# A change to a kernel

A Trainium2 kernel in raw Bass. Each change is traced through the code before it is run; then its result is given, and at the end why.

## The inputs

From the reference program:

~~~python
kernel_name = 'mk_decoder_preln_d1_seqx_r2_84d666'
~~~

The reference program's inputs, by name, type and shape:

~~~text
x: float32 [16, 100, 512]
ctx_1024: float32 [16, 722, 512]
L0_attn_WQ: float32 [512, 2048]
L0_attn_bQ: float32 [2048]
L0_attn_WK: float32 [512, 512]
L0_attn_bK: float32 [512]
L0_attn_WV: float32 [512, 2048]
L0_attn_bV: float32 [2048]
L0_attn_WO: float32 [512, 512]
L0_attn_bO: float32 [512]
L0_attn_sink_scalars: float32 [64]
L0_attn_v_nulls: float32 [64, 32]
L0_xattn_Wq: float32 [512, 512]
L0_xattn_bq: float32 [512]
L0_xattn_Wk: float32 [512, 512]
L0_xattn_bk: float32 [512]
L0_xattn_Wv: float32 [512, 512]
L0_xattn_bv: float32 [512]
L0_xattn_Wo: float32 [512, 512]
L0_xattn_bo: float32 [512]
L0_ffn_w_freq_real: float32 [512, 512]
L0_ffn_w_freq_imag: float32 [512, 512]
L0_ffn_bias: float32 [512]
~~~

## The kernel

This version passes the check below. Parts that the changes do not touch are left out, as marked.

~~~python
from contextlib import ExitStack
import numpy as np
import concourse.bass as bass
import concourse.mybir as mybir
F32 = mybir.dt.float32
F32R = mybir.dt.float32r
ALU = mybir.AluOpType
ACT = mybir.ActivationFunctionType
AX = mybir.AxisListType
B, T, D, KV = 16, 100, 512, 722
DH, NH, NBR = 32, 16, 4
CC = D // 128
# ... lines 13 to 21 left out
class At:
    def __init__(self, const, reg=None, factor=1):
        self.const, self.reg, self.factor = const, reg, factor
    def next(self, n=1):
        return At(self.const + n, self.reg, self.factor)
    def count(self, per, k):
        n = self.const * per + k
        return n if self.reg is None else self.reg * (self.factor * per) + n
def need(eng, sem, value):
    if not isinstance(value, int) or value > 0:
        eng.wait_ge(sem, value)
def settle(eng):
    eng.nop(nofuse=True)
class Order:
    def __init__(self, eng, sem):
        self.eng, self.sem, self.n = eng, sem, 0
# ... lines 38 to 41 left out
    def after(self, n):
# ... lines 43 to 48 left out
def split3(pe, out, ah, al, bh, bl, start, stop):
    pe.matmul(out, ah, bh, start=start, stop=False)
    pe.matmul(out, ah, bl, start=False, stop=False)
    return pe.matmul(out, al, bh, start=False, stop=stop)
# ... lines 53 to 56 left out
FOLDS = ("pp", "mp", "pm", "mm")
EVEN, BETWEEN, ODD = slice(0, D // 2 + 1), slice(1, D // 2), slice(D // 2 + 1, D)
class Early:
    def __init__(self, nc, A, ctx):
        self.signs_in, self.w_in = (ctx.enter_context(nc.semaphore(n)) for n in ("early_signs_in", "early_w_in"))
        self.fold_in = [ctx.enter_context(nc.semaphore(f"early_fold_in{c}")) for c in range(CC)]
        with ExitStack() as below:
            sb = lambda n, s: below.enter_context(nc.sbuf_tensor("early_" + n, s, F32))
# ... lines 65 to 68 left out
    def load(self, sp):
        A = self.A
        sp.dma_start(self.signs[:, :, :, :], A["fold_signs"]).then_inc(self.signs_in, 16)
        for c in range(CC):
            rows = slice(128 * c, 128 * c + 128)
# ... lines 74 to 79 left out
def self_program(nc, A, early, x1_dram, y3_dram):
    NQ = NL * D
# ... lines 82 to 88 left out
    SV = 2
    with ExitStack() as ctx:
        sb = lambda n, s, d=F32: ctx.enter_context(nc.sbuf_tensor("sa_" + n, s, d))
        ps = lambda n, s: ctx.enter_context(nc.psum_tensor("sa_" + n, s, F32))
        sem = lambda n: ctx.enter_context(nc.semaphore("sa_" + n))
# ... lines 94 to 112 left out
        V = sb("V", [T + 1, NL, D])
        pick = sb("pick", [T + 1, 64 + DH])
        rden, rb = sb("rden", [128, T]), sb("rb", [128, NL, CC * T])
        ctxT = rb[:, 0, :].rearrange("p (c q) -> p c q", c=CC)
# ... lines 117 to 132 left out
        s_mm, e_ready, masked = sem("s_mm"), sem("e_ready"), sem("masked")
# ... lines 134 to 165 left out
        def spread(c, k):
            at = DH * k + c
# ... lines 168 to 214 left out
        def _(pool):
# ... lines 216 to 226 left out
            def nulls():
                pool.wait_ge(setup_in, 16 * len(SETUP))
                pool.drain()
                for n in range(NL):
                    pool.tensor_tensor(V[0:1, n, :], V[0:1, n, :], null_bias[n], ALU.subtract).then_inc(null_values, 1)
# ... lines 232 to 237 left out
            def body(b, cur, prev, nxt, far):
# ... lines 239 to 283 left out
                if far:
                    pool.wait_ge(var_ready, b.next(2).count(1, 1))
# ... lines 286 to 289 left out
        def _(act):
            def highs(units):
                for u in units:
                    _, _, high, _, c, to = UNITS[u]
                    act.wait_ge(staged[u % RING], 16 * (u // RING + 1))
                    act.activation(high[:, c, to], stage[u % RING], ACT.Copy).then_inc(hi_made, 1)
# ... lines 296 to 309 left out
            def body(b, cur, prev, nxt, far):
                bn = b.next()
                def value(br):
                    act.wait_ge(v_mm, b.count(NL, br + 1))
                    act.activation(V[0:T, br, :], pp[0:T, v_bank(br), :], ACT.Copy).then_inc(v_ready, 1)
# ... lines 315 to 320 left out
                if prev:
                    need(act, y_mm, b.count(1, -1))
                    for n in range(NL):
                        act.wait_ge(rb_mm, b.count(HK * NL, HK * (n + 1 - NL)))
                        act.activation(rb[:, n, :], rb_bank[n], ACT.Copy).then_inc(rb_ready, 1)
                if nxt and not cur:
                    highs(range(CC))
                for g in range(QC // 4):
                    if cur and g == 1:
                        value(2)
                    if cur:
                        act.wait_ge(hT_mm, b.count(QC // 4, g + 1))
                        act.activation(qkTh[:, 4 * g:4 * g + 4, :], heads(pp[:, hT_bank(g), 0:4 * T], 4),
                                       ACT.Copy).then_inc(hT_hi, 1)
                    if nxt and g == 1:
                        act.wait_ge(xT_mm, bn.count(1, 1))
                        act.activation(xTh[:, :, :], heads(pt[:, 0:CC * T], CC), ACT.Copy).then_inc(xT_hi, 1)
                if nxt and not cur:
                    highs(range(CC, 3 * CC))
                for g in range(QB + 1):
                    if nxt and not cur and 0 < g < QB:
                        highs(range((g + 1) * CC + CC, (g + 2) * CC + CC))
                    if cur and g < NH // 4:
                        for h in range(4 * g, 4 * g + 4):
                            act.wait_ge(s_mm, b.count(NH, h + 1))
# ... lines 346 to 356 left out
        def _(dve):
            order = Order(dve, dve_order)
            then = lambda ins: order.after(order.mark(ins))
            def lows(units):
                for u in units:
                    _, _, high, low, c, to = UNITS[u]
                    dve.wait_ge(hi_made, u + 1)
                    dve.tensor_tensor(low[:, c, to], stage[u % RING], high[:, c, to].bitcast(F32),
                                      ALU.subtract).then_inc(lo_made, 1)
# ... lines 366 to 384 left out
            def body(b, cur, prev, nxt, far):
# ... lines 386 to 404 left out
                def normalised(n):
                    need(dve, xT_mm, n)
                    dve.wait_ge(rstd_ready, n + 1)
                    dve.tensor_scalar(xn[:, :], xin[:, :], mv[:, 0:1], rstd[:, :],
                                      ALU.subtract, ALU.mult).then_inc(xn_ready, 1)
                def low(g):
                    dve.wait_ge(hT_hi, b.count(QC // 4, g + 1))
                    dve.tensor_tensor(qkTl[:, 4 * g:4 * g + 4, :], heads(pp[:, hT_bank(g), 0:4 * T], 4),
                                      qkTh[:, 4 * g:4 * g + 4, :].bitcast(F32), ALU.subtract).then_inc(hT_lo, 1)
# ... lines 414 to 425 left out
                def turned():
# ... lines 427 to 429 left out
                    dve.tensor_tensor(xTl[:, :, :], xT[:, :, :], xTh[:, :, :].bitcast(F32), ALU.subtract).then_inc(xT_lo, 1)
                def summed():
                    at = bn.const if bn.reg is None else bn.reg + bn.const
                    dve.tensor_reduce(xsum[:, :, bass.ds(at, 1)], xT[:, :, :], AX.X, ALU.add).then_inc(sum_ready, 1)
# ... lines 434 to 524 left out
        def _(pe):
# ... lines 526 to 535 left out
            def body(b, cur, prev, nxt, far):
# ... lines 537 to 549 left out
                if prev:
# ... lines 551 to 554 left out
                    for n in range(NL):
                        for g in range(CC):
                            for k in range(HK):
                                rows = slice(DH * k, DH * k + DH)
# ... lines 559 to 592 left out
                for n in range(QB):
                    if cur:
                        for h in range(4 * n, 4 * n + 4):
# ... lines 596 to 599 left out
                            rows, g = slice(DH * (h % 4), DH * (h % 4) + DH), h // 4
                            q = lambda t: t[rows, g:NL * 4:4, :]
                            k = lambda t: t[rows, NL * 4 + g, :]
                            split3(pe, heads(pq[0:T, h % 4, 0:NL * T], NL), k(qkTh), k(qkTl), q(qkTh), q(qkTl),
                                   True, True).then_inc(s_mm, 1)
                    if nxt:
# ... lines 606 to 611 left out
                        cols = slice(D * n, D * n + D)
# ... lines 613 to 616 left out
                if cur and not nxt:
                    pe.wait_ge(sum_ready, B)
                    pe.wait_ge(x1_ready, b.count(1, 0))
                    for o in range(CC):
                        for c in range(CC):
                            at = NQ - SV * D + 128 * o
# ... lines 623 to 654 left out
class Tile:
    REST = 4 * T - 3 * 128
    def __init__(self, i):
        self.i = i
        self.rest = i == 12
# ... lines 660 to 673 left out
def cross_program(nc, A, early, x1_dram, y3_dram, out_dram):
    NT = 13
    TILES = [Tile(i) for i in range(NT)]
    STEPS = [TILES[2 * s:2 * s + 2] for s in range(7)]
    RUN = [(b, s) for b in range(B) for s in range(7 - b % 2)]
# ... lines 679 to 683 left out
    SPLIT = 150
    RING, SLOTS = 4, 6
    SLICES = [(half, kind, n) for half in range(2) for kind, n in
              [("K", g) for g in range(4)] + [("V", 3 * half + k) for k in range(3)]]
# ... lines 688 to 694 stand in the diff
    with ExitStack() as ctx:
        sb = lambda n, s, d=F32: ctx.enter_context(nc.sbuf_tensor("ca_" + n, s, d))
        ps = lambda n, s: ctx.enter_context(nc.psum_tensor("ca_" + n, s, F32))
        sem = lambda n: ctx.enter_context(nc.semaphore("ca_" + n))
        chunks = lambda t, n: t.rearrange("p (c d) -> p c d", c=n)
        KH, K32, KL, V = [None, None], [None, None], [None, None], [None, None]
        def own(p):
            KH[p] = sb(f"KH{p}", [128, CC, KV], F32R)
            with ExitStack() as below:
                K32[p] = below.enter_context(nc.sbuf_tensor(f"ca_K32{p}", [128, CC, KV], F32))
            KL[p] = sb(f"KL{p}", [128, CC, KV], F32R)
# ... lines 706 to 709 left out
        S = [sb(f"S{r}", [128, KV]) for r in range(SLOTS)]
# ... lines 711 to 720 left out
        minus_half, minus_one = sb("minus_half", [T, 1]), sb("minus_one", [128, 1])
        raw = sb("raw", [128, 2, 2, HALF])
# ... lines 723 to 729 stand in the diff
        NR = sb("NR", [128, 2, PAIR])
        second_rest = sb("second_rest", [128, 4 * REST])[3 * DH:128, :]
        ctxT = sb("ctxT", [128, CC, T])
        xin, x2 = (sb(n, [T, D]) for n in ("xin", "x2"))
        total, squares, away, rstd, center = (sb(n, [T, 1]) for n in ("total", "squares", "away", "rstd", "center"))
        xT, qT = sb("xT", [128, CC, T]), sb("qT", [128, CC, T])
        with ExitStack() as below:
            acc = below.enter_context(nc.psum_tensor("ca_acc", [128, 2 * CC, 512], F32))
        pS, pT = ps("pS", [128, 1024]), ps("pT", [128, 1024])
        pO, pF, pX = ps("pO", [128, 512]), ps("pF", [128, 2, 512]), ps("pX", [128, 512])
        scores = pS[:, SPLIT:SPLIT + KV]
# ... lines 741 to 745 left out
        zeroed, bias_mm, bias_ready = sem("zeroed"), sem("bias_mm"), sem("bias_ready")
# ... lines 747 to 750 left out
        kv_mm, kv_out, k_hi, k_lo = sem("kv_mm"), sem("kv_out"), sem("k_hi"), sem("k_lo")
        total1_ready, mean1_ready, squares1_ready, rstd1_ready, xn1_ready, x1T_mm, x1T_ready = (
            sem(n) for n in ("total1_ready", "mean1_ready", "squares1_ready", "rstd1_ready", "xn1_ready", "x1T_mm",
                             "x1T_ready"))
# ... lines 755 to 761 stand in the diff
        picked, f_ready, z_ready, rz_ready, p_ready = (sem(n) for n in ("picked", "f_ready", "z_ready", "rz_ready", "p_ready"))
        pt_mm, pt_ready, o_mm, o_kept, ot_ready = (
# ... lines 764 to 773 left out
        def position(b, i):
            return 12 * b.const + (b.const + 1) // 2 + i
        assert all(position(At(b), i) == n for n, (b, i) in enumerate(PLACE))
        def step_of(b, t):
            return RUN.index((b.const, t.i // 2))
        def ring(b, t):
            return 2 * (step_of(b, t) % 2) + t.i % 2
        def slot(b, t):
            return 2 * (step_of(b, t) % 3) + t.i % 2
        def last_user(b, t, place):
            for n in range(position(b, t.i) - 1, -1, -1):
                ob, oi = PLACE[n]
                if place(At(ob), TILES[oi]) == place(b, t):
                    return n, At(ob), TILES[oi]
# ... lines 788 to 795 stand in the diff
            return 24 * b.const + (b.const + 1) // 2 + n
        def each_batch(eng, body):
            body(At(-1), 1, tiles=False, prev=False, nxt=True)
            body(At(0), 0, tiles=True, prev=False, nxt=True)
            for n in range(1, B - 1):
                body(At(n), n % 2, tiles=True, prev=True, nxt=True)
            body(At(B - 1), 1, tiles=True, prev=True, nxt=False)
            body(At(B), 0, tiles=False, prev=True, nxt=False)
        def batch_of(dram, b, n):
            i = b.const + n if b.reg is None else b.reg * b.factor + (b.const + n)
            return dram[bass.ds(i, 1)].rearrange("o t d -> (o t) d")
        def tiles_at(s, b, par, tiles, prev, nxt):
            if tiles and s == 6 and b.const % 2:
                return [], [], [], [], []
            at = RUN.index((b.const, s)) if tiles else (s - 7 if b.const < 0 else len(RUN) + s)
# ... lines 811 to 865 left out
        @block.gpsimd
        def _(pool):
# ... lines 868 to 875 stand in the diff
            order.finish()
            def key_low(bn, pn, n):
# ... lines 878 to 881 left out
                pool.tensor_tensor(KL[pn][:, g, k0:k0 + kn], K32[pn][:, g, k0:k0 + kn],
                                   KH[pn][:, g, k0:k0 + kn].bitcast(F32), ALU.subtract).then_inc(k_lo, 1)
            def context_low(bn, piece):
                kn, cs = HALVES[piece // 2][1], slice(2 * (piece % 2), 2 * (piece % 2) + 2)
# ... lines 886 to 888 left out
                pool.tensor_tensor(cL[:, cs, 0:kn], raw[:, piece % 2, :, 0:kn], cH[:, cs, 0:kn].bitcast(F32),
                                   ALU.subtract).then_inc(ctx_lo, 1)
            def shifts(tb, tp, t):
                r = ring(tb, t)
                pool.wait_ge(peaked, done(tb, t.i))
                pool.tensor_scalar(shift[:, r:r + 1], top[r][:, 0:1], -SCALE, None,
                                   ALU.mult).then_inc(shift_ready, 1)
            def weights(tb, tp, t):
                r, k = ring(tb, t), slot(tb, t)
                pool.wait_ge(e_ready, done(tb, t.i))
                pool.wait_ge(f_ready, done(tb, t.i))
                pool.tensor_tensor(S[k][:, :], S[k][:, :], W[r][:, :], ALU.subtract).then_inc(p_ready, 1)
            def inverse(tb, tp, t):
# ... lines 902 to 905 left out
                pool.wait_ge(z_ready, done(tb, t.i))
# ... lines 907 to 909 left out
            def scales(sem):
                order.after(order.mark(pool.tensor_scalar(rstd[:, :], squares[:, :], 1.0 / D, LN_EPS, ALU.mult, ALU.add)))
                order.after(order.mark(pool.tensor_tensor(rstd[:, :], rstd[:, :], minus_half[:, :], ALU.pow)))
                pool.tensor_tensor(center[:, :], away[:, :], rstd[:, :], ALU.mult).then_inc(sem, 1)
            def place_output(tb, tp, t):
                n = group_of(t)
                if n is None or t.rest:
                    return
                if n == 0:
                    need(pool, y_mm, tb.count(1, 0))
                pool.wait_ge(o_kept, kept(tb, n + 1))
                pool.tensor_tensor(ctxT[:, n, :], NR[:, 0, 0:T], NR[:, 1, 0:T], ALU.mult).then_inc(ot_ready, 1)
            def query_low(bn):
# ... lines 923 to 940 stand in the diff
                    cur, last, old, coming, older = tiles_at(s, b, par, tiles, prev, nxt)
                    first, second = (slices(s, part, b, par, tiles, nxt) for part in range(2))
# ... lines 943 to 951 left out
                        weights(*x)
                    for x in last:
# ... lines 954 to 962 stand in the diff
                    if s == 0 and nxt:
                        pool.wait_ge(squares1_ready, bn.count(1, 1))
                        scales(rstd1_ready)
                    if s == 3 and prev:
                        pool.wait_ge(squares2_ready, b.count(1, 0))
                        scales(rstd2_ready)
# ... lines 969 to 977 stand in the diff
                    if s == 1 and prev:
                        pool.wait_ge(bias_ready, 1)
# ... lines 980 to 984 left out
        def _(pe):
# ... lines 986 to 1000 left out
            pe.wait_ge(zeroed, 5)
            pe.wait_ge(w_lo, len(WSPLIT))
            def project(bn, pn, n):
# ... lines 1004 to 1009 left out
                for c in range(CC):
                    if kind == "K":
                        cols = slice(128 * k, 128 * k + 128)
                        last = split3(pe, pF[:, n % 2, 0:kn], WkH[:, c, cols], WkL[:, c, cols],
                                      cH[:, c, 0:kn], cL[:, c, 0:kn], c == 0, c == CC - 1)
                    else:
                        keys = slice(KEY0[k] - k0, KEY0[k] - k0 + 128)
                        last = split3(pe, pF[:, n % 2, :], cH[:, c, keys], cL[:, c, keys],
                                      WvH[:, c, :], WvL[:, c, :], c == 0, c == CC - 1)
                last.then_inc(kv_mm, 1)
            def transposed(x, sem):
                for c in range(CC):
                    last = pe.transpose(pX[:, T * c:T * c + T], x[:, 128 * c:128 * c + 128], ident[0:T, 0:T])
# ... lines 1023 to 1050 stand in the diff
                need(pe, pt_ready, done(tb, t.i) - 1)
                for k in range(KC):
                    last = pe.transpose(pT[:, 128 * k:128 * k + 128],
                                        S[slot(tb, t)][:, KEY0[k]:KEY0[k] + 128], ident[:, :])
                last.then_inc(pt_mm, 1)
            def rest_values(tb, tp, t):
                r = slot(tb, t)
                pe.wait_ge(pt_ready, done(tb, t.i))
                pe.wait_ge(rz_ready, done(tb, t.i))
                pe.wait_ge(o_kept, kept(tb, GROUPS - 1))
                pe.wait_ge(kv_out, tb.next().count(NSL, NSL))
                pe.matmul(pO[3 * DH:128, DEN:DEN + PAIR], rZ[:, r:r + 1].broadcast_to((128, DH)), ident[:, :],
# ... lines 1063 to 1069 stand in the diff
                                             PT[0][:, k, at:at + REST], start=k == 0, stop=k == KC - 1)
                last.then_inc(o_mm, 1)
            def strip_order(sizes):
                at, order = {}, []
                for n, (strip, columns) in enumerate(sizes):
                    for k in range(KC):
                        order.append((at.get(strip, 0), n, k))
                        at[strip] = at.get(strip, 0) + columns
                return [(n, k) for _, n, k in sorted(order)]
            def values(one, two):
                blocks = []
                for tb, tp, t in (one, two):
                    if t.i == 0:
                        pe.wait_ge(kv_out, tb.count(NSL, NSL))
                    blocks += [(tb, tp, t, x) for x in t.blocks()]
                tb, tp, t = one
                need(pe, o_kept, kept(tb, sum(x.t == 2 for x in TILES[:t.i])))
                tb, tp, t = two
                pe.wait_ge(pt_ready, done(tb, t.i))
                pe.wait_ge(rz_ready, done(tb, t.i))
                for tb, tp, t, (_, cols, to, g, q) in blocks:
                    r, at = slot(tb, t), T * (g % 2)
                    pe.matmul(pO[to:to + DH, DEN + at + q.start:DEN + at + q.stop],
                              rZ[:, r:r + 1].broadcast_to((128, DH)), ident[:, cols], start=True, stop=True)
                for n, k in strip_order([(x[2], x[4].stop - x[4].start) for _, _, _, x in blocks]):
                    tb, tp, t, (_, cols, to, g, q) = blocks[n]
                    at = T * (g % 2)
                    last = pe.matmul(pO[to:to + DH, NUM + at + q.start:NUM + at + q.stop],
                                     V[tp][:, k, 128 * g + to:128 * g + to + DH], PT[t.i % 2][:, k, cols],
                                     start=k == 0, stop=k == KC - 1)
                    if k == KC - 1:
                        last.then_inc(o_mm, 1)
            def body(b, par, tiles, prev, nxt):
                bn = b.next()
                for s in range(7):
                    cur, last, old, coming, older = tiles_at(s, b, par, tiles, prev, nxt)
                    if old:
# ... lines 1107 to 1120 stand in the diff
                        rest_values(*old[0])
                    if s == 1 and nxt:
                        if b.const == 1:
                            pe.wait_ge(bias_ready, 1)
                        pe.wait_ge(xn1_ready, bn.count(1, 1))
# ... lines 1126 to 1131 stand in the diff
                        pe.wait_ge(q_ready, bn.count(CC, CC))
                        for c in range(CC):
# ... lines 1134 to 1136 left out
                    if s == 2 and prev:
                        if nxt:
                            pe.wait_ge(q_ready, bn.count(CC, CC))
# ... lines 1140 to 1144 left out
                    for x in slices(s, 1, b, par, tiles, nxt):
                        project(*x)
                    if s == 1 and nxt:
# ... lines 1148 to 1151 left out
                                                start=c == 0, stop=c == CC - 1)
                        ins.then_inc(q_mm, 1)
# ... lines 1154 to 1162 stand in the diff
        def _(act):
            act.wait_ge(early.w_in, 16 * len(WSPLIT))
            for u, (wh, _, c) in enumerate(WSPLIT):
                act.activation(wh[:, c, :], early.staged[u][:, :], ACT.Copy).then_inc(w_hi, 1)
            for c in range(CC):
                act.wait_ge(spread_mm, c + 1)
                act.activation(spread[:, c, :], acc[:, CC + c, :], ACT.Copy).then_inc(spread_ready, 1)
            act.wait_ge(setup_in, 16 * len(SETUP))
            act.wait_ge(w_lo, len(WSPLIT))
            act.wait_ge(zeroed, 5)
            def context_high(bn, piece):
# ... lines 1174 to 1178 left out
                act.activation(high[:, cs, 0:kn], raw[:, piece % 2, :, 0:kn], ACT.Copy).then_inc(ctx_hi, 1)
            def keep(bn, pn, n):
                half, kind, k = slice_of(bn, n)
                act.wait_ge(kv_mm, bn.count(NSL, n + 1))
                if kind == "V":
                    scale = tail_keys[:, 0:1] if k == KC - 1 else 1.0
                    act.activation(V[pn][:, k, :], pF[:, n % 2, :], ACT.Copy, scale=scale).then_inc(kv_out, 1)
# ... lines 1186 to 1190 left out
                act.activation(KH[pn][:, k, k0:k0 + kn], whole, ACT.Copy).then_inc(k_hi, 1)
            def exps_left(tb, tp, t):
                r = ring(tb, t)
                act.wait_ge(picked, done(tb, t.i))
                act.wait_ge(shift_ready, done(tb, t.i))
                act.activation(W[r][:, :], W[r][:, :], ACT.Exp, bias=shift[:, r:r + 1],
                               scale=SCALE).then_inc(f_ready, 1)
                need(act, rz_ready, last_user(tb, t, ring)[0] + 1)
                act.activation(top[r][:, :], top[r][:, :], ACT.Exp, bias=shift[:, r:r + 1],
                               scale=SCALE, accum_out=Z[:, r:r + 1]).then_inc(z_ready, 1)
            def exps(tb, tp, t):
                r, k = ring(tb, t), slot(tb, t)
                act.wait_ge(removed, done(tb, t.i))
                act.wait_ge(shift_ready, done(tb, t.i))
                act.activation(S[k][:, :], S[k][:, :], ACT.Exp, bias=shift[:, r:r + 1],
# ... lines 1206 to 1218 stand in the diff
                act.activation(PT[t.i % 2][:, :, :], chunks(pT[:, 0:KC * 128], KC), ACT.Copy).then_inc(pt_ready, 1)
            def keep_output(tb, tp, t):
# ... lines 1221 to 1223 left out
                need(act, ot_ready, tb.count(GROUPS, n))
                if n == 0 and tb.const % 2:
                    act.wait_ge(second_ready, (tb.const + 1) // 2)
                act.wait_ge(o_mm, parts_done(tb, t))
                if t.rest:
                    src, out = chunks(pO[3 * DH:128, 0:4 * T], 2)[:, :, 0:PAIR], NR[3 * DH:128, :, :]
# ... lines 1230 to 1232 left out
                act.activation(out, src, ACT.Copy).then_inc(o_kept, 1)
            def high_query(bn, after):
                need(act, s_mm, after)
                act.wait_ge(q_ready, bn.count(CC, CC))
# ... lines 1237 to 1246 stand in the diff
                need(act, out_ready, bn.count(1, -2))
                act.activation(pX[0:T, :], xin[:, :], ACT.Copy, accum_out=total[:, 0:1]).then_inc(total1_ready, 1)
# ... lines 1249 to 1255 left out
            def body(b, par, tiles, prev, nxt):
                bn, pn = b.next(), 1 - par
                for s in range(7):
                    cur, last, old, coming, older = tiles_at(s, b, par, tiles, prev, nxt)
                    if s == 0 and tiles and nxt:
                        first_total(bn)
                    if old:
                        keep_weights_T(*old[0])
                    for x in older:
                        if not x[2].rest:
# ... lines 1266 to 1276 stand in the diff
                    if s == 3 and prev:
# ... lines 1278 to 1287 stand in the diff
                        keep_output(*old[0])
                    if s == 1 and nxt:
                        act.wait_ge(x1T_mm, bn.count(1, 1))
# ... lines 1291 to 1303 stand in the diff
                        act.activation(ctxT[3 * DH:128, :, T - REST:T], chunks(second_rest, 4), ACT.Copy).then_inc(ot_ready, 1)
                    if s == 4 and prev:
# ... lines 1306 to 1319 left out
                    if s == 0 and not tiles and nxt:
                        for c in range(CC):
                            act.wait_ge(M_mm, c + 1)
                            act.activation(M[:, c, :], acc[:, c, :], ACT.Copy, scale=1.0 / D).then_inc(M_ready, 1)
                    for x in slices(s, 1, b, par, tiles, nxt):
                        keep(*x)
                    if s == 2 and prev:
                        act.wait_ge(y_mm, b.count(1, 0))
                        act.activation(x2[:, :], pX[0:T, :], ACT.Copy, accum_out=total[:, 0:1]).then_inc(x2_ready, 1)
                    if s == 1 and nxt:
                        act.wait_ge(q_mm, bn.count(1, 1))
# ... lines 1331 to 1336 stand in the diff
                    if s in (0, 3) and tiles and nxt:
                        for piece in range(2):
# ... lines 1339 to 1342 left out
                    if s == 6 and prev:
                        act.wait_ge(f_mm, b.count(1, 0))
                        act.activation(x2[:, :], pX[0:T, :], ACT.Copy).then_inc(out_ready, 1)
# ... lines 1346 to 1349 left out
        def _(dve):
# ... lines 1351 to 1353 left out
            for c in range(CC):
# ... lines 1355 to 1357 left out
                for f in (1, 2, 3):
                    for kind in range(2):
                        cols = ODD if kind else (EVEN if FOLDS[f] == "pm" else BETWEEN)
# ... lines 1361 to 1369 left out
            dve.memset(pO[:, :], 0.0).then_inc(zeroed, 1)
            for u, (wh, wl, c) in enumerate(WSPLIT):
                dve.wait_ge(w_hi, u + 1)
                dve.tensor_tensor(wl[:, c, :], early.staged[u][:, :], wh[:, c, :].bitcast(F32),
                                  ALU.subtract).then_inc(w_lo, 1)
            def first_context_low(bn, piece):
                kn, cs = HALVES[piece // 2][1], slice(2 * (piece % 2), 2 * (piece % 2) + 2)
                high, low = context_of(bn, piece // 2)
                dve.wait_ge(ctx_hi, piece + 1)
                dve.tensor_tensor(low[:, cs, 0:kn], raw[:, piece % 2, :, 0:kn], high[:, cs, 0:kn].bitcast(F32),
                                  ALU.subtract).then_inc(ctx_lo, 1)
            def first_query_low():
                dve.wait_ge(zeroed, 5)
                for h in range(4):
                    rows, cols = slice(DH * h, DH * h + DH), slice(T * h, T * h + T)
# ... lines 1385 to 1394 stand in the diff
                    cur, last, old, coming, older = tiles_at(s, b, par, tiles, prev, nxt)
                    n_of = {}
                    if s == 0 and not tiles and nxt:
                        first_context_low(bn, 0)
                        first_context_low(bn, 1)
# ... lines 1400 to 1406 stand in the diff
                            r = ring(tb, t)
                            if k:
                                if k == 1:
                                    dve.wait_ge(removed, done(tb, t.i))
                                else:
                                    order.after(n_of[t.i])
                                n_of[t.i] = order.mark(dve.max(top[r][:, 8 * k:8 * k + 8], W[r][:, :]))
                        for tb, tp, t in cur:
                            r = ring(tb, t)
                            eight = top[r][:, 8 * k:8 * k + 8]
                            if k == 0:
                                need(dve, p_ready, last_user(tb, t, ring)[0] + 1)
                                dve.wait_ge(peaked, done(tb, t.i))
                                dve.match_replace(W[r][:, :], eight, S[slot(tb, t)][:, :], REMOVED).then_inc(removed, 1)
                                continue
                            order.after(n_of[t.i])
# ... lines 1423 to 1426 left out
                                n_of[t.i] = order.mark(ins)
                        if k == 3 and s == 1 and prev and b.const % 2:
# ... lines 1429 to 1437 stand in the diff
                            dve.wait_ge(setup_in, 16 * len(SETUP))
                            dve.tensor_tensor(bias_o[:, :], pX[0:T, :], bias_o[:, :], ALU.add).then_inc(bias_ready, 1)
# ... lines 1440 to 1453 left out
def kernel(**inputs):
# ... lines 1455 to 1458 left out
    cols = lambda v: np.ascontiguousarray(v.reshape(-1, 128).T)
    swap = lambda v: np.ascontiguousarray(np.swapaxes(v, -1, -2))
# ... lines 1461 to 1500 left out
~~~

## The check

Each version is built for the chip and then run in the instruction-level simulator with its race detector on. The run must end, and the outputs must be finite and agree with the reference within bounds. A version can fail by a data race, a semaphore race, a deadlock, NaN or inf, wrong values, a read of memory that it has not written, or a refusal by the build. The simulator fills memory that was never written with NaN and refuses most reads of bytes that still belong to an earlier tile. The race detector takes semaphore waits and drains, with what follows from them, as order. Queue order serves between TensorE's matmuls and transposes, except in the row-tile case below; on another engine it does not order a compute instruction's write after an earlier compute instruction's read, whatever the distance. It also counts as data races, when nothing orders them, two engines on one PSUM bank and 32-partition quadrant, reads included; two matmuls from different row tiles of one tiling mode into one bank and quadrant; and two Pool instructions in which different Q7 cores both read or both write the same 16 partitions, the cores being counted from each operand's start partition. A wait on an engine's compute instruction covers its earlier compute instructions. Most reads of SBUF or PSUM bytes last written under another tensor's name are refused, padding included.

## Change 1, to the kernel above

~~~diff
--- before.py
+++ after.py
@@ -688,7 +688,7 @@
     NSL = len(SLICES)
     FIRST_SLICES = sorted(SLICES, key=lambda x: x[1])
     PLAN = [([12], [13]), ([], [0, 1]), ([2], [3]), ([4, 5], [6]), ([], [7, 8, 9]), ([10], []), ([], [11])]
-    PAIR_PLAN = [([12], [13]), ([], [0, 1]), ([2], [3]), ([4, 5], [6]), ([7], [8, 9, 10]), ([], []), ([], [11])]
+    PAIR_PLAN = [([12], [13]), ([], [0, 1]), ([2], [3]), ([4, 5], [6]), ([7], [8, 9]), ([10], []), ([], [11])]
     FIRST_PLAN = [([8, 9, 10], [11, 12, 13]), ([], [0, 1]), ([2], [3]), ([4], []), ([], []), ([], []), ([5, 6, 7], [])]
     for plan in (PLAN, PAIR_PLAN, FIRST_PLAN):
         assert [n for a, b in plan[1:] + plan[:1] for n in a + b] == list(range(NSL))
@@ -723,7 +723,7 @@
         cH, cL = sb("cH", [128, CC, HALF], F32R), sb("cL", [128, CC, HALF], F32R)
         QH, QL = sb("QH", [128, CC, 4 * T], F32R), sb("QL", [128, CC, 4 * T], F32R)
         REST = Tile.REST
-        RH, RL = (sb(n, [128, 4 * 4 * REST], F32R) for n in ("RH", "RL"))
+        RQ = [sb(f"RQ{p}", [128, 4, 2 * REST]) for p in range(2)]
         top = [sb(f"top{r}", [128, TOPK]) for r in range(RING)]
         shift, Z, rZ = (sb(n, [128, r]) for n, r in (("shift", RING), ("Z", RING), ("rZ", SLOTS)))
         PT = [sb(f"PT{n}", [128, KC, 128]) for n in range(2)]
@@ -755,7 +755,7 @@
         mean2_ready, squares2_ready, rstd2_ready, xn2_ready, x2T_mm, x2T_ready = (
             sem(n) for n in ("mean2_ready", "squares2_ready", "rstd2_ready", "xn2_ready", "x2T_mm", "x2T_ready"))
         xb_in, xb_ready = sem("xb_in"), sem("xb_ready")
-        q_mm, q_ready, q_hi, q_lo = sem("q_mm"), sem("q_ready"), sem("q_hi"), sem("q_lo")
+        q_mm, q_ready, q_hi, q_lo, rq_ready = sem("q_mm"), sem("q_ready"), sem("q_hi"), sem("q_lo"), sem("rq_ready")
         s_mm, s_ready, shift_ready, e_ready = sem("s_mm"), sem("s_ready"), sem("shift_ready"), sem("e_ready")
         peaked, removed = sem("peaked"), sem("removed")
         second_ready = sem("second_ready")
@@ -788,8 +788,6 @@
             return -1, None, None
         def done(b, i):
             return position(b, i) + 1
-        def scored(b, n):
-            return 13 * b.const + b.const % 2 + n
         def kept(b, n):
             return 4 * b.const + (b.const + 1) // 2 + n
         def parts(b, n):
@@ -868,8 +866,8 @@
             for i in range(B):
                 pool.dma_start(x1_dram[i], y3_dram[i:i + 1, :].broadcast_to((T, D)),
                                accum_op=ALU.add).then_inc(x1_whole, 16)
-            for t in (QH[:, :, :], QL[:, :, :], RH[:, :], RL[:, :]):
-                pool.memset(t.bitcast(F32), 0.0).then_inc(zeroed, 1)
+            for t in (QH[:, :, :].bitcast(F32), QL[:, :, :].bitcast(F32), RQ[0][:, :, :], RQ[1][:, :, :]):
+                pool.memset(t, 0.0).then_inc(zeroed, 1)
             order = Order(pool, pool_order)
             order.mark(pool.memset(minus_half[:, :], -0.5))
             order.mark(pool.memset(minus_one[:, :], -1.0))
@@ -923,18 +921,11 @@
                 pool.drain()
                 for h in range(4):
                     rows, cols = slice(DH * h, DH * h + DH), slice(T * h, T * h + T)
-                    pool.wait_ge(q_hi, bn.count(5, h + 1))
-                    need(pool, q_lo, bn.count(5, h))
+                    pool.wait_ge(q_hi, bn.count(4, h + 1))
+                    need(pool, q_lo, bn.count(4, h))
                     pool.tensor_tensor(QL[rows, :, cols], qT[rows, :, :], QH[rows, :, cols].bitcast(F32),
                                        ALU.subtract).then_inc(q_lo, 1)
-                pool.wait_ge(q_lo, bn.count(5, 4))
-            def rest_query_low(bn):
-                pool.drain()
-                pool.wait_ge(q_hi, bn.count(5, 5))
-                pool.tensor_tensor(chunks(RL[3 * DH:128, :], 16)[:, 0:16:5, :], qT[3 * DH:128, :, T - REST:T],
-                                   chunks(RH[3 * DH:128, :], 16)[:, 0:16:5, :].bitcast(F32),
-                                   ALU.subtract).then_inc(q_lo, 1)
-                pool.wait_ge(q_lo, bn.count(5, 5))
+                pool.wait_ge(q_lo, bn.count(4, 4))
             def body(b, par, tiles, prev, nxt):
                 bn, pn = b.next(), 1 - par
                 for s in range(7):
@@ -954,9 +945,6 @@
                         inverse(*x)
                     for x in cur:
                         shifts(*x)
-                    if s == 5 and tiles and nxt and not b.const % 2:
-                        query_low(bn)
-                        rest_query_low(bn)
                     for x in first + second:
                         if slice_of(x[0], x[2])[1] == "K":
                             key_low(*x)
@@ -969,9 +957,8 @@
                     if s in (0, 3) and tiles and nxt:
                         for piece in range(2):
                             context_low(bn, 2 * (s // 3) + piece)
-                    if s == 4 and tiles and nxt and b.const % 2:
+                    if s == 4 and tiles and nxt:
                         query_low(bn)
-                        rest_query_low(bn)
                     if s == 4 and prev:
                         pool.wait_ge(xn2_ready, b.count(1, 0))
                         pool.tensor_tensor(x2[:, :], x2[:, :], bias_f[:, :], ALU.add).then_inc(x2f_ready, 1)
@@ -1023,28 +1010,27 @@
                 last.then_inc(sem, 1)
             KEYS = [(slice(0, 512 - SPLIT), slice(SPLIT, 512)), (slice(512 - SPLIT, KV), slice(512, KV + SPLIT))]
             def score(tb, tp, t):
-                if t.rest:
-                    rest_score(tb, tp, scored(tb, NT - 1))
-                    return
                 if t.i == 0:
-                    pe.wait_ge(q_lo, tb.count(5, 4))
+                    pe.wait_ge(q_lo, tb.count(4, 4))
                 if t.t == 0:
                     pe.wait_ge(k_lo, tb.count(8, 5 + t.g))
-                need(pe, s_ready, scored(tb, t.i))
+                need(pe, s_ready, position(tb, t.i))
                 rows = slice(128 * t.t, 128 * t.t + 128)
                 for keys, cols in KEYS:
                     last = split3(pe, pS[:, cols], QH[:, t.g, rows], QL[:, t.g, rows],
                                   KH[tp][:, t.g, keys], KL[tp][:, t.g, keys], True, True)
                 last.then_inc(s_mm, 1)
-            def rest_score(tb, tp, before):
-                pe.wait_ge(q_lo, tb.count(5, 5))
-                pe.wait_ge(k_lo, tb.count(8, 8))
-                pe.wait_ge(s_ready, before)
+            def rest_score(tb, tp, t):
+                nb = tb.next()
+                pe.wait_ge(rq_ready, nb.count(1, 1))
+                pe.wait_ge(k_lo, nb.count(8, 8))
+                pe.wait_ge(s_ready, position(tb, t.i))
+                terms = [(p, k) for p in (tp, 1 - tp) for k in (KH, KL)]
                 for keys, cols in KEYS:
-                    for g in range(4):
-                        rows = slice(4 * REST * g, 4 * REST * g + 4 * REST)
-                        last = split3(pe, pS[0:4 * REST, cols], RH[:, rows], RL[:, rows],
-                                      KH[tp][:, g, keys], KL[tp][:, g, keys], g == 0, g == 3)
+                    for n, (p, k) in enumerate(terms):
+                        for g in range(4):
+                            last = pe.matmul(pS[DH * g:DH * g + DH, cols], RQ[p][3 * DH:128, g, :],
+                                             k[p][3 * DH:128, g, keys].bitcast(F32), start=n == 0, stop=n == len(terms) - 1)
                 last.then_inc(s_mm, 1)
             def weights_T(tb, tp, t):
                 pe.wait_ge(p_ready, done(tb, t.i))
@@ -1063,7 +1049,7 @@
                           start=True, stop=True)
                 for p in (tp, 1 - tp):
                     for g in range(4):
-                        at = 4 * REST * p + REST * g
+                        at = 2 * REST * g + REST * p
                         for k in range(KC):
                             last = pe.matmul(pO[3 * DH:128, NUM + at:NUM + at + REST],
                                              V[p][:, k, 128 * g + 3 * DH:128 * g + 128],
@@ -1107,14 +1093,17 @@
                         weights_T(*old[0])
                     if coming and not tiles:
                         pe.wait_ge(M_ready, CC)
-                    if coming:
+                    swap = s == 5 and tiles
+                    if coming and not swap:
                         score(*coming[0])
-                    if s == 5 and prev:
+                    def spectral():
                         pe.wait_ge(x2T_ready, b.count(1, 0))
                         for c in range(CC):
                             pe.matmul(pX[0:T, :], xT[:, c, :], M[:, c, :], start=c == 0, stop=False)
                         pe.wait_ge(x2f_ready, b.count(1, 0))
                         pe.matmul(pX[0:T, :], ident[0:T, 0:T], x2[:, :], start=False, stop=True).then_inc(f_mm, 1)
+                    if s == 5 and prev and (b.const % 2 or not tiles):
+                        spectral()
                     for x in slices(s, 0, b, par, tiles, nxt):
                         project(*x)
                     if len(old) == 1:
@@ -1126,6 +1115,13 @@
                         transposed(xin, x1T_mm)
                     if len(old) > 1:
                         weights_T(*old[1])
+                    if swap and not b.const % 2:
+                        rest_score(*coming[0])
+                        if prev:
+                            spectral()
+                    if swap and b.const % 2 and coming:
+                        score(*coming[0])
+                        values(*old)
                     if len(coming) > 1:
                         score(*coming[1])
                     if s == 2 and tiles and not prev:
@@ -1154,9 +1150,7 @@
                     if s == 4 and prev:
                         pe.wait_ge(xn2_ready, b.count(1, 0))
                         transposed(xin, x2T_mm)
-                    if s == 5 and tiles and not b.const % 2:
-                        rest_score(bn, 1 - par, scored(b, NT))
-                    if len(old) > 1:
+                    if len(old) > 1 and not (swap and b.const % 2 and coming):
                         values(*old)
             each_batch(pe, body)
         @block.scalar
@@ -1206,13 +1200,8 @@
                                scale=SCALE).then_inc(e_ready, 1)
             def keep_scores(tb, tp, t):
                 need(act, pt_mm, last_user(tb, t, slot)[0] + 1)
-                n = scored(tb, t.i + 1)
-                rows = slice(0, 4 * REST) if t.rest else slice(0, 128)
-                act.wait_ge(s_mm, n)
-                act.activation(S[slot(tb, t)][rows, :], scores[rows, :], ACT.Copy).then_inc(s_ready, 1)
-            def keep_second_rest(tb, tp, t):
-                act.wait_ge(s_mm, scored(tb, NT + 1))
-                act.activation(S[slot(tb, t)][4 * REST:128, :], scores[0:4 * REST, :], ACT.Copy).then_inc(s_ready, 1)
+                act.wait_ge(s_mm, done(tb, t.i))
+                act.activation(S[slot(tb, t)][:, :], scores[:, :], ACT.Copy).then_inc(s_ready, 1)
             def keep_weights_T(tb, tp, t):
                 need(act, o_mm, parts(tb, 2 * (t.i - t.i % 2)))
                 act.wait_ge(pt_mm, done(tb, t.i))
@@ -1237,10 +1226,12 @@
                 for h in range(4):
                     rows = slice(DH * h, DH * h + DH)
                     act.activation(QH[rows, :, T * h:T * h + T], qT[rows, :, :], ACT.Copy).then_inc(q_hi, 1)
-            def high_rest_query(bn, after):
-                need(act, s_mm, after)
-                act.activation(chunks(RH[3 * DH:128, :], 16)[:, 0:16:5, :], qT[3 * DH:128, :, T - REST:T],
-                               ACT.Copy).then_inc(q_hi, 1)
+            def rest_query(bn, p):
+                nb = bn.const - bn.const % 2
+                need(act, s_mm, position(At(nb), 0))
+                act.wait_ge(q_ready, bn.count(CC, CC))
+                act.activation(RQ[p][3 * DH:128, :, REST * p:REST * p + REST], qT[3 * DH:128, :, T - REST:T],
+                               ACT.Copy).then_inc(rq_ready, 1)
             def first_total(bn):
                 act.wait_ge(x_in, bn.count(16, 16))
                 need(act, xn2_ready, bn.count(1, -2))
@@ -1266,11 +1257,10 @@
                             keep_output(*x)
                     for x in last:
                         exps_left(*x)
-                    if s == 5 and tiles and nxt and not b.const % 2:
-                        high_query(bn, scored(b, NT - 1))
                     if s == 2 and not tiles and nxt:
                         high_query(bn, 0)
-                    if coming:
+                    swap = s == 5 and tiles
+                    if coming and not swap:
                         keep_scores(*coming[0])
                     if s == 0 and tiles and nxt:
                         first_squares(bn)
@@ -1278,10 +1268,6 @@
                         act.wait_ge(mean2_ready, b.count(1, 0))
                         act.activation(pX[0:T, :], x2[:, :], ACT.Square, bias=away[:, 0:1],
                                        accum_out=squares[:, 0:1]).then_inc(squares2_ready, 1)
-                    if s == 5 and tiles and nxt and not b.const % 2:
-                        high_rest_query(bn, scored(b, NT))
-                    if s == 2 and not tiles and nxt:
-                        high_rest_query(bn, 0)
                     for x in slices(s, 0, b, par, tiles, nxt):
                         keep(*x)
                     if len(old) == 1:
@@ -1291,13 +1277,12 @@
                         act.activation(xT[:, :, :], chunks(pX[:, 0:CC * T], CC), ACT.Copy).then_inc(x1T_ready, 1)
                     if len(old) > 1:
                         keep_weights_T(*old[1])
+                    if swap and coming:
+                        keep_scores(*coming[0])
                     if len(coming) > 1:
                         keep_scores(*coming[1])
-                    if s == 5 and tiles and not b.const % 2:
-                        keep_second_rest(*coming[0])
-                    if s == 4 and tiles and nxt and b.const % 2:
-                        high_query(bn, scored(b, NT - 1))
-                        high_rest_query(bn, scored(b, 0))
+                    if s == 4 and tiles and nxt:
+                        high_query(bn, position(b, NT - 1))
                     if s == 2 and prev and not b.const % 2:
                         act.wait_ge(ot_ready, b.count(GROUPS, -1))
                         act.wait_ge(second_ready, b.const // 2)
@@ -1331,6 +1316,8 @@
                         for c in range(CC):
                             act.activation(qT[:, c, :], pX[:, T * c:T * c + T], ACT.Identity,
                                            bias=bq[:, c:c + 1]).then_inc(q_ready, 1)
+                    if s == 2 and nxt:
+                        rest_query(bn, 1 - par)
                     if s == 4 and prev:
                         act.wait_ge(x2T_mm, b.count(1, 1))
                         act.activation(xT[:, :, :], chunks(pX[:, 0:CC * T], CC), ACT.Copy).then_inc(x2T_ready, 1)
@@ -1385,10 +1372,6 @@
                     dve.wait_ge(q_hi, h + 1)
                     dve.tensor_tensor(QL[rows, :, cols], qT[rows, :, :], QH[rows, :, cols].bitcast(F32),
                                       ALU.subtract).then_inc(q_lo, 1)
-                dve.wait_ge(q_hi, 5)
-                dve.tensor_tensor(chunks(RL[3 * DH:128, :], 16)[:, 0:16:5, :], qT[3 * DH:128, :, T - REST:T],
-                                  chunks(RH[3 * DH:128, :], 16)[:, 0:16:5, :].bitcast(F32),
-                                  ALU.subtract).then_inc(q_lo, 1)
             def body(b, par, tiles, prev, nxt):
                 bn, pb = b.next(), b.next(-1)
                 for s in range(7):
@@ -1400,7 +1383,7 @@
                     for tb, tp, t in cur:
                         r = ring(tb, t)
                         need(dve, z_ready, last_user(tb, t, ring)[0] + 1)
-                        dve.wait_ge(s_ready, scored(tb, t.i + 1 + t.rest))
+                        dve.wait_ge(s_ready, done(tb, t.i))
                         dve.max(top[r][:, 0:8], S[slot(tb, t)][:, :]).then_inc(peaked, 1)
                     for k in range(TOPK // 8):
                         for tb, tp, t in cur:
@@ -1429,9 +1412,9 @@
                             dve.wait_ge(ot_ready, b.count(GROUPS, -1))
                             dve.wait_ge(o_kept, kept(b, 0))
                             rest = [chunks(NR[3 * DH:128, i, :], 8) for i in range(2)]
-                            dve.tensor_tensor(ctxT[3 * DH:128, :, T - REST:T], rest[0][:, 0:4, :], rest[1][:, 0:4, :],
+                            dve.tensor_tensor(ctxT[3 * DH:128, :, T - REST:T], rest[0][:, 0:8:2, :], rest[1][:, 0:8:2, :],
                                               ALU.mult).then_inc(ot_ready, 1)
-                            dve.tensor_tensor(chunks(second_rest, 4), rest[0][:, 4:8, :], rest[1][:, 4:8, :],
+                            dve.tensor_tensor(chunks(second_rest, 4), rest[0][:, 1:8:2, :], rest[1][:, 1:8:2, :],
                                               ALU.mult).then_inc(second_ready, 1)
                         if k == 1 and s == 3 and tiles and not prev:
                             dve.wait_ge(bias_mm, 1)
~~~

### Trace

1. The hunks, in the diff's order:
 - PAIR_PLAN: step 4 part 1 loses slice 10, and step 5 part 0 gains it.
 - RH and RL (F32R) become RQ[0] and RQ[1] (F32, [128, 4, 32]).
 - A new semaphore, rq_ready, is added. `scored` is removed, and counts now use `position`/`done`.
 - The Pool memsets now cover QH, QL, RQ[0] and RQ[1].
 - Pool query_low: q_lo/q_hi go from 5 to 4 per batch. rest_query_low is gone, and the call is at s == 4 for both parities.
 - PE: `score` has new counts. rest_score is rewritten with column tiles in pS. rest_values has a new `at`. Step 5 is reordered.
 - ACT: keep_scores covers all rows. keep_second_rest and high_rest_query are gone. rest_query is added at s == 2. Step 5 is reordered, and high_query is at s == 4.
 - DVE: the RL write is gone, the s_ready wait is changed, and NR is read with stride 2.

2. PAIR_PLAN. Rotated, the entries read 0,1 / 2,3 / 4,5,6 / 7,8,9 / 10 / 11 / 12,13, so the list is 0..13 and the assert holds. Slice 10 now lies in step 5 part 0. If K slices come first (FIRST_SLICES sorts them that way), 0..7 are the keys and are all projected by step 4, before rest_score in step 5. The function `slices` is left out, so this is only the apparent use.

3. RQ space and zeroing. REST = 400 − 384 = 16. RH and RL took 1024 B each per partition; each RQ takes 512 B, so space shrinks. `pool.memset(t, 0.0).then_inc(zeroed, 1)` runs four times and DVE's pO memset adds the fifth. ACT has `act.wait_ge(zeroed, 5)` before its bodies, and PE has the same wait. The zero halves of RQ are therefore written before any read.

4. rest_score operands. Stationary: RQ[p][96:128, g, :], 32 rows by 32 columns, fp32. Moving: KH or KL [96:128, g, keys] seen as fp32, 362 and 360 columns. Output: pS[32g:32g+32, 150:512] and [.., 512:872], each inside one bank. Row tile 96 is the same for all, and the four column tiles are four quadrants. The Trainium skill's PSUM page says that a first matmul's flag clears the bank in the quadrants it writes, so four interleaved groups in different quadrants do not disturb each other. `start=n == 0` occurs once per g and column range. RQ[0] has data in columns 0..15 and RQ[1] in 16..31, so the sum over p puts batch p at rows 32g+16p. This is legal and consistent.

5. The layout downstream. `at = 2 * REST * g + REST * p` picks the same rows from PT. NR in 8 chunks has index 2g+p, and DVE reads 0:8:2 for the first batch and 1:8:2 for the second. These agree. keep_scores now copies all 128 rows, and every row of pS is written by the four g.

6. Counts of s_mm and s_ready. position(b, i) = 12b + (b+1)//2 + i, checked against PLACE by an assert. Batch 0 has 13 tiles (0..12), batch 1 has 12 (13..24), and batch 2 starts at 25. Each score or rest_score adds one to s_mm, and each keep_scores adds one to s_ready. Tile n scores after s_ready ≥ n and is kept after s_mm ≥ n+1. The pair closes, and PE can lead ACT by one tile at most.

7. q_hi/q_lo. high_query increments four times and query_low four times, with count(4, h+1). In body 0 at s == 4, `high_query(bn, position(b, NT - 1))` waits for s_mm ≥ 12, which tile 11 gives in that step. In body 1 it waits for 18+... corrected: 12 + 1 + 12 = 25, i.e. all of tiles 13..24, again reached when tiles 10 and 11 are scored at s == 4. This closes, and it shows what `coming` means: step s scores the tiles of step s+1. Step 5 of an even batch agrees, since rest_score must then receive tile 12 of STEPS[6].

8. Step 5 order in an even batch. PE runs weights_T(old[0]), project slice 10, weights_T(old[1]), rest_score, spectral, values. ACT runs keep_weights_T(old[0]), keep slice 10, keep_weights_T(old[1]), keep_scores. The orders match. rest_score waits rq_ready ≥ nb.count(1, 1), which is 2 for batch 0. Body −1 gives the first increment and body 0 the second, both at s == 2. Body 0 passes this wait.

9. rest_query's own waits. The lines are `nb = bn.const - bn.const % 2` and `need(act, s_mm, position(At(nb), 0))`, called by `if s == 2 and nxt: rest_query(bn, 1 - par)`. Trips:
 - body −1: bn = 0, nb = 0, value 0, no wait.
 - body 0: bn = 1, nb = 0, value 0, no wait.
 - body 1: bn = 2, nb = 2, value 24 + 3//2 = 25.
 - body 2: bn = 3, nb = 2, value 25.
 - body 3: bn = 4, value 48 + 5//2 = 50, and so on up to body 14.
 The value 25 means that every tile of batches 0 and 1 has been scored. Has that happened at s == 2 of body 1?

10. Body 1 at s == 2. By step 7, ACT has kept tiles up to batch 1's tile 7 (the `coming` of step 2), so s_ready = 13 + 8 = 21, and s_mm = 21 too. PE goes on to step 3 and may score tile 8, since `need(pe, s_ready, position(tb, t.i))` asks for 21. Then s_mm = 22. Tile 9 needs s_ready ≥ 22, which needs ACT's keep_scores of tile 8 in step 3. That stands after rest_query in ACT's program, and rest_query waits for s_mm ≥ 25.

11. Can anything else raise s_mm? The printed increments are the ends of `score` and `rest_score`, both on PE and both behind s_ready. keep_scores is the only printed source of s_ready, and it is on ACT. No other engine breaks the cycle: ACT waits for PE's tiles 9, 10 and 11, and PE waits for ACT's copy of tile 8. Even if tiles_at, which is left out, ran otherwise, ACT would have to keep tile 10 of batch 1 before the end of step 2. The wait of 25 at s == 4 in high_query fits only the one-step lead.

12. Remaining places. qT is rewritten by ACT at s == 1 after rest_query read it in the previous body; later ACT instructions are covered by s_ready waits on PE whose s_mm ACT awaits, which orders it. For odd batches in step 5, PE puts values(*old) between the two scores, and ACT keeps both transposes before keep_scores, so no crossing appears. The pX use by the moved spectral depends partly on left-out lines; body 0 has no prev, so it is not met before body 1.

13. Weighing. The arithmetic of the new rest scores, their layout and the bank use close. The wait in rest_query asks, for every even bn above 0, for scores a whole batch too late, and this is certain on every schedule. It is met in body 1 at s == 2, before anything else found. The forecast is that the kernel stops with ACT and PE waiting on each other.

Verdict before the run: it deadlocks (chance of passing: 3 in 100).

### Result

The version deadlocked.

~~~text
DeadlockException: Deadlock detected!
simulate(): machine quiescent with 18 timeline(s) still parked — deadlock:
  Core 0: ACT waits for PE, PE waits for ACT.
  Core 0: ACT is stuck at I-23302 (EventSemaphore, just before kernel.py:1233): ca_s_mm (Sem213) is 22 and must be >= 25. PE I-13629 (Matmult, kernel.py:52) would add 1, but comes 12 instructions after I-13616, where PE is stuck; 177 more instructions would add to it.
  Core 0: PE is stuck at I-13616 (Matmult, kernel.py:1039): ca_pt_ready (Sem226) is 15 and must be >= 16. ACT I-23306 (Activation, kernel.py:1208) would add 1, but comes 3 instructions after I-23302, where ACT is stuck; 184 more instructions would add to it.
  Core 0: PL is stuck at I-9976 (Tensor
~~~

## Trying a fix

Steps 9 to 11 found it: ACT's `ca_s_mm` 22 against 25 is `rest_query` in body 1. PE parks even before tile 9's scores, in `weights_T` of tile 3, at `pt_ready` 15 of 16. The wait should ask for the preceding pair's `rest_score`: 13 here.

~~~diff
--- before.py
+++ after.py
@@ -1229,5 +1229,5 @@
             def rest_query(bn, p):
                 nb = bn.const - bn.const % 2
-                need(act, s_mm, position(At(nb), 0))
+                need(act, s_mm, position(At(nb - 1), 0))
                 act.wait_ge(q_ready, bn.count(CC, CC))
                 act.activation(RQ[p][3 * DH:128, :, REST * p:REST * p + REST], qT[3 * DH:128, :, T - REST:T],
~~~

For `nb` 2 and 4 the wait becomes 13 and 38, exactly the count after tile 12 of batches 0 and 2, the last reader of `RQ`; for `nb` 0 it is -12 and is skipped. ACT has already passed those counts when it kept the scores. No space changes. The risk is a hidden fault from body 1 on: step 5 of odd batches, the moved `spectral`, or the numbers of the rest scores. The printed orders agree, so passing is likely. Chance of passing: 77 in 100.

The patched version passed the check.

The run confirms that the lower count ends the deadlock and shows no second fault in the simulator; the patched version was not run on a chip. The patch cures the fault and gives up no part of the change. It adds no order: `keep_scores` of tile 12 has made ACT wait for the same 13, or 38, before `rest_query` needs it. No other printed place shows the same slip. The hunks were tested only together.

## Why change 1 failed

The deciding rule comes from the code and the message: each engine's waits stand in program order, and no printed instruction on a third engine gives either increment. An overwrite has to be ordered after the last read of the old contents. Its guard may count further only where what it counts needs none of the waiting engine's own later work.

Before the change, `high_rest_query` ran behind the last rest score that read the old contents, with `scored(b, NT)` in even batches and `scored(b, 0)` in odd ones, counts that PE had no need of ACT's later work to reach.

A chip would hang too, since the semaphore cycle is in the program; the Trainium skill's page on debugging hangs names unsatisfiable waits as a cause.

The trace in hindsight. The forecast was right. Steps 9 and 10 decided it: the wait of 25 at s == 2 of body 1 and `s_mm` stopping at 22 both match the message.

Step 11 is false in "PE waits for ACT's copy of tile 8": PE stops earlier, in `weights_T(*old[1])`, on an increment that ACT's `keep_weights_T` would give. Step 10's `s_ready` wait for tile 9 is real but comes later. The cycle between ACT and PE is the same.

The patched version settles the doubts about layout, banks, zeroing and `spectral` in steps 3 to 8 and 12 for the simulator. Steps 2 and 12 rested partly on left-out lines. Step 2's keys at 0..7 fit only the sorted `FIRST_SLICES`: in the printed `SLICES` the keys are 0..3 and 7..10, so by that list slice 10 is the eighth key. It is then projected in step 5, ahead of `rest_score` in PE's order, and not by step 4.

To carry over. When a change adds a buffer that is refilled, work out the overwrite guard as the count of the last read of the old contents, and compare it with the highest count the other engine can reach before the waiting engine's next increments.
